# A change to a kernel

A Trainium2 kernel in raw Bass. Each change is traced through the code before it is run; then its result is given, and at the end why.

## The reference

~~~python
import numpy as np
import jax
import jax.numpy as jnp
def _softmax(x, axis=-1):
    return jax.nn.softmax(x, axis=axis)
def _gelu(x):
    return jax.nn.gelu(x, approximate=True)
def _silu(x):
    return jax.nn.silu(x)
def _sigmoid(x):
    return jax.nn.sigmoid(x)
def _layernorm(x, axis=-1, eps=1e-05):
    m = jnp.mean(x, axis=axis, keepdims=True)
    v = jnp.var(x, axis=axis, keepdims=True)
    return (x - m) / jnp.sqrt(v + eps)
def _scatter_add(tgt, idx, src, axis=0):
    return tgt.at[idx].add(src)
def _segment_sum(src, seg, n):
    return jax.ops.segment_sum(src, seg, n)
kernel_name = 'mk_recurrent_d1_jaxref_r8_8d5eb6'
def setup_inputs(seed: int=0):
    np.random.seed(seed)
    _w = jnp.asarray
    def _L0_attn_setup():
        import jax, jax.numpy as jnp
        import numpy as np
        H = 512
        D_IN = 1024
        N = 16
        K = 4
        R = 32
        EPS = 1e-06
        def rms_forward(x, eps=EPS):
            xf = x.astype(jnp.float32)
            var = jnp.mean(xf * xf, axis=-1, keepdims=True)
            return (xf * jax.lax.rsqrt(var + eps)).astype(x.dtype)
        key = jax.random.key(seed)
        ks = jax.random.split(key, 10)
        s = 0.02
        hidden_states = jax.random.normal(ks[0], (2, 128, H), dtype=jnp.float32)
        W_in = jax.random.normal(ks[1], (2 * D_IN, H), dtype=jnp.float32) * s
        conv_w = jax.random.normal(ks[2], (D_IN, K), dtype=jnp.float32) * 0.2
        conv_b = jax.random.normal(ks[3], (D_IN,), dtype=jnp.float32) * 0.02
        W_x = jax.random.normal(ks[4], (R + 2 * N, D_IN), dtype=jnp.float32) * s
        W_dt = jax.random.normal(ks[5], (D_IN, R), dtype=jnp.float32) * s
        b_dt = jax.random.normal(ks[6], (D_IN,), dtype=jnp.float32) * 0.02
        A_log = jnp.log(jnp.broadcast_to(jnp.arange(1, N + 1, dtype=jnp.float32)[None, :], (D_IN, N)))
        D = jnp.ones((D_IN,), dtype=jnp.float32)
        W_out = jax.random.normal(ks[7], (H, D_IN), dtype=jnp.float32) * s
        return {'hidden_states': hidden_states, 'W_in': W_in, 'conv_w': conv_w, 'conv_b': conv_b, 'W_x': W_x, 'W_dt': W_dt, 'b_dt': b_dt, 'A_log': A_log, 'D': D, 'W_out': W_out}
    _L0_attn_in = _L0_attn_setup()
    def _L0_ffn_setup():
        import jax, jax.numpy as jnp
        import numpy as np
        TOP_K = 2
        key = jax.random.key(seed)
        k1, k2, k3 = jax.random.split(key, 3)
        B, S, H, O, E = (32, 1, 512, 512, 8)
        x = jax.random.normal(k1, (B, S, H), dtype=jnp.float32)
        gate_w = jax.random.normal(k2, (H, E), dtype=jnp.float32) * 0.02
        expert_w = jax.random.normal(k3, (E, H, O), dtype=jnp.float32) * 0.02
        return {'x': x, 'gate_w': gate_w, 'expert_w': expert_w}
    _L0_ffn_in = _L0_ffn_setup()
    _d = {'L0_attn_hidden_states': _L0_attn_in['hidden_states'], 'L0_attn_W_in': _L0_attn_in['W_in'], 'L0_attn_conv_w': _L0_attn_in['conv_w'], 'L0_attn_conv_b': _L0_attn_in['conv_b'], 'L0_attn_W_x': _L0_attn_in['W_x'], 'L0_attn_W_dt': _L0_attn_in['W_dt'], 'L0_attn_b_dt': _L0_attn_in['b_dt'], 'L0_attn_A_log': _L0_attn_in['A_log'], 'L0_attn_D': _L0_attn_in['D'], 'L0_attn_W_out': _L0_attn_in['W_out'], 'L0_ffn_gate_w': _L0_ffn_in['gate_w'], 'L0_ffn_expert_w': _L0_ffn_in['expert_w']}
    _x0 = _d['L0_attn_hidden_states']
    _d['L0_attn_hidden_states'] = jax.random.normal(jax.random.fold_in(jax.random.key(seed), 1), (2, 1024, 512), dtype=_x0.dtype)
    del _x0
    return _d
def reference(L0_attn_hidden_states, L0_attn_W_in, L0_attn_conv_w, L0_attn_conv_b, L0_attn_W_x, L0_attn_W_dt, L0_attn_b_dt, L0_attn_A_log, L0_attn_D, L0_attn_W_out, L0_ffn_gate_w, L0_ffn_expert_w):
    def _L0_attn_ref(hidden_states, W_in, conv_w, conv_b, W_x, W_dt, b_dt, A_log, D, W_out):
        import jax, jax.numpy as jnp
        import numpy as np
        H = 512
        D_IN = 1024
        N = 16
        K = 4
        R = 32
        EPS = 1e-06
        def rms_forward(x, eps=EPS):
            xf = x.astype(jnp.float32)
            var = jnp.mean(xf * xf, axis=-1, keepdims=True)
            return (xf * jax.lax.rsqrt(var + eps)).astype(x.dtype)
        b, L, _ = hidden_states.shape
        proj = hidden_states @ W_in.T
        x, gate = (proj[..., :D_IN], proj[..., D_IN:])
        xpad = jnp.pad(x, ((0, 0), (K - 1, 0), (0, 0)))
        xc = conv_b
        for j in range(K):
            xc = xc + conv_w[:, j] * xpad[:, j:j + L, :]
        x = jax.nn.silu(xc)
        ssm = x @ W_x.T
        ts, Bm, Cm = (ssm[..., :R], ssm[..., R:R + N], ssm[..., R + N:])
        ts = rms_forward(ts)
        Bm = rms_forward(Bm)
        Cm = rms_forward(Cm)
        dt = jax.nn.softplus(ts @ W_dt.T + b_dt)
        A = -jnp.exp(A_log.astype(jnp.float32))
        def step(state, inp):
            dt_t, B_t, C_t, u_t = inp
            dA = jnp.exp(dt_t[..., None] * A)
            state = state * dA + (dt_t * u_t)[..., None] * B_t[:, None, :]
            y = jnp.einsum('bdn,bn->bd', state, C_t)
            return (state, y)
        init = jnp.zeros((b, D_IN, N), dtype=jnp.float32)
        xs = (dt.transpose(1, 0, 2), Bm.transpose(1, 0, 2), Cm.transpose(1, 0, 2), x.transpose(1, 0, 2))
        _, ys = jax.lax.scan(step, init, xs)
        y = ys.transpose(1, 0, 2) + x * D
        y = y * jax.nn.silu(gate)
        return y @ W_out.T
    def _L0_ffn_ref(x, gate_w, expert_w):
        import jax, jax.numpy as jnp
        import numpy as np
        TOP_K = 2
        E = expert_w.shape[0]
        gate_logits = jnp.einsum('bsh,he->bse', x, gate_w)
        top_vals, top_idx = jax.lax.top_k(gate_logits, TOP_K)
        probs = jax.nn.softmax(top_vals, axis=-1)
        onehot = jax.nn.one_hot(top_idx, E, dtype=x.dtype)
        w_e = jnp.einsum('bsk,bske->bse', probs, onehot)
        expert_out = jnp.einsum('bsh,eho->bseo', x, expert_w)
        out = jnp.einsum('bseo,bse->bso', expert_out, w_e)
        return out
    x = L0_attn_hidden_states
    xn = _layernorm(x, axis=-1)
    s = _L0_attn_ref(xn, L0_attn_W_in, L0_attn_conv_w, L0_attn_conv_b, L0_attn_W_x, L0_attn_W_dt, L0_attn_b_dt, L0_attn_A_log, L0_attn_D, L0_attn_W_out)
    g = _silu(_L0_ffn_ref(xn, L0_ffn_gate_w, L0_ffn_expert_w))
    x = x + s * g
    return x
_drawn_inputs = setup_inputs
def setup_inputs(seed=0):
    import zlib
    import numpy as np
    out = dict(_drawn_inputs(seed))
    spreads = {'L0_attn_D': (1.0, 0.6)}
    factors = {'L0_attn_W_in': 5.904,
     'L0_attn_conv_w': 5.01,
     'L0_attn_conv_b': 8.0,
     'L0_attn_W_x': 5.56,
     'L0_attn_W_dt': 8.0,
     'L0_attn_b_dt': 8.0,
     'L0_attn_A_log': 8.0,
     'L0_attn_W_out': 5.007,
     'L0_ffn_gate_w': 5.901,
     'L0_ffn_expert_w': 5.058}
    for name, (base, spread) in spreads.items():
        noise = np.random.default_rng([zlib.crc32(name.encode()), seed]).standard_normal(out[name].shape)
        drawn = base * np.exp(spread * noise) if base else spread * noise
        out[name] = jnp.asarray(drawn.astype(out[name].dtype))
    for name, factor in factors.items():
        out[name] = (out[name] * factor).astype(out[name].dtype)
    return out
~~~

## The kernel

This version passes the check below. Parts that the changes do not touch are left out, as marked.

~~~python
from contextlib import ExitStack
import concourse.bass as bass
from concourse import mybir
F32 = mybir.dt.float32
I32 = mybir.dt.int32
ALU = mybir.AluOpType
ACT = mybir.ActivationFunctionType
AX_X = mybir.AxisListType.X
P = 128
BATCH, SEQ, H = 2, 1024, 512
D_IN, N, K, R, E = 1024, 16, 4, 32, 8
TOK = BATCH * SEQ
TC = 512
NCH = TOK // TC
PER_ROW = SEQ // TC
NT = D_IN // P
HK = H // P
TT = TC // P
NG = 4
NQ = N // NG
CH = P // NG
NR = P // CH
UNITS = NR * NQ
# ... lines 24 to 29 stand in the diff
RING = 4
LAST_NORMS = 12
VECTOR_TURNS = (7, 8, 9)
WARM = 26
REP = 16 * NR
RT = SEQ // P
SLOTS = 2 * RT + E - 1
ROWS = SLOTS * P
CONSTS = 2 * P + SLOTS + RT + P + BATCH * (E + 1)
FOUR_QUADS = (4, 6, 20, 22)
POOL_QUADS = {n: (0, 1, 2, 3) if n in FOUR_QUADS else (0, 1, 2) for n in range(TILES) if 2 <= n % (PER_ROW * NT) < 14}
POOL_QUADS[15], POOL_QUADS[30] = (0, 1), (0,)
# ... lines 42 to 48 stand in the diff
    return sum(j not in VECTOR_TURNS for j in range(k))
def vector_turns(k):
    return k - act_turns(k)
def pe_log(k):
    return 2 <= k < TILES and k not in VECTOR_LOG
def pe_logs(k):
    return sum(pe_log(j) for j in range(k))
def slots_at(c, t):
    return SLOT_STEPS[c // PER_ROW].get(NT * (c % PER_ROW) + t, (None, None))
def early_x(c, t):
    return EARLY_X.get(t) if c < NCH - 1 else None
def late_x(c, t):
    return LATE_X.get(t) if c < NCH - 1 else None
def pool_pairs(m):
    return sum(on_pool(k) for k in range(m))
def on_pool(m):
    return m % NQ in POOL_QUADS.get(m // NQ, ())
def dve_pairs(m):
    return m - pool_pairs(m)
def kept_states(m):
    c, rest = divmod(m, NQ * NT)
    kept = 2 * NQ * NT * ((c + 1) // 2)
    return kept + (2 * rest if c % PER_ROW < PER_ROW - 1 else 0)
def scan_moe(nc, x, wx_in, wg_in, wdt_in, wxp, wring, gate_w, means, a_log, conv_w, conv_b, d_skip,
             token_ids, route_consts, bc_dram, rep_rows, xn_rows, xnT_rows, order, slot_rows, s_rows, out):
    with ExitStack() as ctx:
# ... lines 75 to 78 left out
        def sem(name):
            return ctx.enter_context(nc.semaphore(name))
        xnT = sb("xnT", 2, HK, TC)
        w_out = sb("w_out", NT, H)
        drive = sb("drive", RING, NR, TC)
        rep = sb("rep", 2, NR, 2, TC)
# ... lines 85 to 91 left out
        xy = sb("xy", 2, NT, TC)
        gate = sb("gate", TC)
        moe = sb("moe", TT, H)
        b_all, c_all = sb("b_all", NQ, TC), sb("c_all", NQ, TC)
# ... lines 96 to 106 left out
        state = sb("state", NT * UNITS)
        a_neg = sb("a_neg", NT * UNITS)
        cw, cb, dsk = sb("cw", NT * K), sb("cb", NT), sb("dsk", NT)
        ident = sb("ident", P)
        stack = sb("stack", CH)
        diag = sb("diag", P)
# ... lines 113 to 129 left out
        beats = drive[:, RING - 1, 0:2, :].rearrange("p r (t f e) -> p (r t) f e", f=E, e=E)
        consts = spare[3][:, 0:CONSTS]
        before, ones, slot_no = consts[:, 0:P], consts[:, P:2 * P], consts[:, 2 * P:2 * P + SLOTS]
# ... lines 133 to 140 left out
        x_w = drive[:, 0:2, :, :].rearrange("p s r t -> p (s r) t")
        later_xnT = xy[:, 1, :, :].rearrange("p (c k) t -> p c k t", k=HK)
        pair_buf = [x_slot[:, 0, :], xT_slot[:, :, :].rearrange("p k m -> p (k m)"), y_slot[:, :], res[:, :]]
        sc = ps("sc_ps", NR, TC)
        y_ps, x_ps, dt_ps, f_ps = ps("y_ps", TC), ps("x_ps", TC), ps("dt_ps", TC), ps("f_ps", TC)
        pos, count = f_ps[:, 0:P], f_ps[:, P:P + BATCH * E]
        tiles, tile1 = (f_ps[:, lo:lo + BATCH * (E + 1)].rearrange("p (b e) -> p b e", e=E + 1) for lo in (160, 192))
# ... lines 148 to 152 left out
        def x_bank(j):
            return (x_ps[:, :], sc[:, 2, :], sc[:, 3, :])[j % 3] if j < NT else x_ps[:, :]
        def padded(j):
            if j >= NT or j % 3 == 0:
                return x_pad[:, :]
            return drive[:, 1 + j % 3, 0:2, :].rearrange("p r t -> p (r t)")[:, 0:TC + K - 1]
        def first_rows(c, i):
            return moe[:, i, :] if c < NCH - 1 else xy[:, 0, i, :]
        def second_rows(c, i):
            return pair_buf[i] if c < NCH - 1 else xy[:, 0, TT + i, :]
        def out_bank(c, i):
            if c < NCH - 1:
                return x_ps[:, :] if i % 2 == 0 else f_ps[:, :]
            return (x_ps[:, :], dt_ps[:, :], f_ps[:, :], sc[:, 0, :])[i]
        def gate_bank(c, t):
            return x_ps if t == NT - 1 and c < NCH - 1 else dt_ps
        def ssm_bank(c):
            return dt_ps if c == 0 else x_ps
        def mean_bank(c):
            return x_ps if c == 0 else dt_ps
        def residual(c, i):
            return w_ring[:, 1, i, :] if c < NCH - 1 else xnT[:, 0, i, :]
        def turn_bank(k):
            return (sc[:, 0, :], sc[:, 1, :], y_ps[:, :], f_ps[:, :])[k % 4]
        def turned(k):
            c, j = divmod(k, TT)
# ... lines 179 to 195 left out
        s_b = [sem(f"s_b{q}") for q in range(NQ)]
        s_c = [sem(f"s_c{q}") for q in range(NQ)]
# ... lines 198 to 205 left out
        a_exp, a_ok = sem("a_exp"), sem("a_ok")
        dve_link, act_link = sem("dve_link"), sem("act_link")
        ln_v, ln_r = sem("ln_v"), sem("ln_r")
        xn_ok = sem("xn_ok")
        tr_mm, tr_ev, tr_dv = sem("tr_mm"), sem("tr_ev"), sem("tr_dv")
        rs_ok = sem("rs_ok")
        lgT_mm, lgT_ok, lg_mm = sem("lgT_mm"), sem("lgT_ok"), sem("lg_mm")
        lg_d, lg_e = sem("lg_d"), sem("lg_e")
        pick_ok, pos_mm = sem("pick_ok"), sem("pos_mm")
        slot_ok, prob_ok = sem("slot_ok"), sem("prob_ok")
        tok_zero = sem("tok_zero")
        s_zero, s_xn = sem("s_zero"), sem("s_xn")
        s_scat, s_list = [sem(f"s_scat{b}") for b in range(BATCH)], sem("s_list")
        s_gx = [sem(f"s_gx{s}") for s in range(2)]
        xt_mm, xt_ev = sem("xt_mm"), sem("xt_ev")
# ... lines 221 to 227 stand in the diff
        g_mm, g_ok = sem("g_mm"), sem("g_ok")
        ssm_mm, sq_ok, mean_mm = sem("ssm_mm"), sem("sq_ok"), sem("mean_mm")
        ssm_r, dtin_ok = sem("ssm_r"), sem("dtin_ok")
# ... lines 231 to 237 stand in the diff
        low_ok, high_ok, pool_ok = sem("low_ok"), sem("high_ok"), sem("pool_ok")
        sum_ok = sem("sum_ok")
        gated = sem("gated")
        f_mm, f_ev = sem("f_mm"), sem("f_ev")
        moe_ok = sem("moe_ok")
        o_mm, o_mul, o_add = sem("o_mm"), sem("o_mul"), sem("o_add")
        kept_mul, last_add = sem("kept_mul"), sem("last_add")
        x_t = x.rearrange("(n p) h -> n p h", p=P)
        out_t = out.rearrange("(n p) h -> n p h", p=P)
        w_rows = wring.rearrange("e p k m -> (e p) k m")
        block = ctx.enter_context(nc.Block())
        def column(t, q, r):
            return t * UNITS + q * NR + r
        def low_done(eng, m):
            if on_pool(m):
# ... lines 253 to 261 left out
        def _(sp):
# ... lines 263 to 266 left out
            for dst, src in ((a_neg[:, :], a_log), (w_ssm[:, :, :], wxp), (w_gate, gate_w),
                             (cw[:, :], conv_w), (cb[:, :], conv_b), (dsk[:, :], d_skip),
# ... lines 269 to 312 left out
            def spread(k):
                sp.wait_ge(s_dtu, 16 * (k + 1))
                if k >= 2:
                    sp.wait_ge(decay_ok, UNITS * (k - 1))
                    drives_done(sp, NQ * (k - 1))
                for r in range(NR):
# ... lines 319 to 324 left out
            def spread_rows(c, q, k, dst, done):
                rows = bc_dram[c, k:k + N, :].rearrange("(o g q) t -> q o g t", o=1, q=NQ)[q]
                sp.dma_start(dst[:, q, :], rows.broadcast_to([CH, NG, TC])).then_inc(done[q], 16)
            def spread_b(c, q):
                if q == 0:
                    sp.wait_ge(s_bc0, 16 * (c + 1))
                if c:
                    drives_done(sp, NQ * (NT * c - 1) + q + 1)
                spread_rows(c, q, 0, b_all, s_b)
            def spread_c(c, q):
                if c:
                    m = NQ * (NT * c - 1) + q
# ... lines 337 to 346 left out
            def load_kept(c):
                b = c // PER_ROW
# ... lines 349 to 351 left out
            def load_residual(c):
# ... lines 353 to 357 left out
                if c % PER_ROW:
# ... lines 359 to 366 left out
            for q in range(1, NQ):
# ... lines 368 to 370 left out
            for n in range(TILES):
                c, t = divmod(n, NT)
                b, even = c // PER_ROW, c % PER_ROW == 0
# ... lines 374 to 383 left out
                if chunk_end:
                    store_rows(c + 1)
                    for q in range(NQ - 1):
# ... lines 387 to 410 left out
                if chunk_end:
                    spread_b(c + 1, NQ - 1)
# ... lines 413 to 430 left out
        def _(pool):
            pool.memset(ident_i[:, :], 0.0).then_inc(id_zero, 1)
            pool.wait_ge(id_zero, 1)
            pool.affine_select(out=ident[:, :], in_=ident_i[:, :], compare_op=ALU.not_equal, fill=1.0, base=0,
                               pattern=[[-1, P]], channel_multiplier=1).then_inc(id_ok, 1)
            pool.memset(slot_tok[:, :], 0).then_inc(tok_zero, 1)
            def put_in_order(b, lo, hi):
                for k in range(RT * b + lo, RT * b + hi):
# ... lines 439 to 456 left out
            def gather_after(b, j):
                if j is None:
                    return
                if j == 0:
                    if b:
                        pool.wait_ge(comb_ok, TT * (PER_ROW * b - 1) + 1)
# ... lines 463 to 466 left out
            def gather_pairs(c, lo, hi):
                b = c // PER_ROW
                if lo == 0:
                    pool.wait_ge(s_ys, 16 * SLOTS * (b + 1))
                if lo == 0 and c < NCH - 1:
                    pool.wait_ge(s_keep, 16 * TT * (b + 1))
                    pool.wait_ge(comb_ok, TT * c)
                elif lo == 0:
                    pool.wait_ge(o_mm, TT * c)
                for i in range(lo, hi):
# ... lines 477 to 482 left out
            def drives(m):
                n, q = divmod(m, NQ)
                if n >= TILES:
                    return
                c, t = divmod(n, NT)
                if m >= RING:
                    pool.wait_ge(sum_ok, m - RING + 1)
# ... lines 490 to 493 left out
                pool.tensor_tensor(drive[:, m % RING, :, :], rep[:, n % 2, :, 1, :],
                                   b_all[:, q:q + 1, :].broadcast_to([P, NR, TC]), ALU.mult).then_inc(drive_ok, 1)
            def low_products(m):
                n, q = divmod(m, NQ)
                if not on_pool(m):
                    return
                c, t = divmod(n, NT)
                pool.wait_ge(scan_ok, NR * m + 2)
                if c % PER_ROW < PER_ROW - 1:
# ... lines 503 to 505 left out
                pool.tensor_tensor(drive[:, m % RING, 0:2, :], drive[:, m % RING, 0:2, :],
                                   c_all[:, q:q + 1, :].broadcast_to([P, 2, TC]), ALU.mult).then_inc(pool_ok, 1)
            def combine(c, lo, hi):
                for k in range(TT * c + lo, TT * c + hi):
                    i = k - TT * c
                    pool.wait_ge(scaled, 2 * (k + 1))
                    pool.tensor_tensor(moe[:, i, :], moe[:, i, :], pair_buf[i], ALU.add).then_inc(comb_ok, 1)
            def multiply_kept(c, lo, hi):
                b = c // PER_ROW
                pool.wait_ge(s_s, 16 * (b + 1))
                for i in range(lo, hi):
                    pool.wait_ge(moe_ok, TT * c + i + 1)
                    pool.tensor_tensor(moe[:, i, :], w_ring[:, 0, i, :], moe[:, i, :], ALU.mult).then_inc(kept_mul, 1)
            def add_residual(c, i):
                b = c // PER_ROW
                if c % PER_ROW:
# ... lines 522 to 525 left out
                pool.tensor_tensor(moe[:, i, :], moe[:, i, :], residual(c, i), ALU.add).then_inc(o_add, 1)
            pool.wait_ge(rs_ok, 1)
            pool.wait_ge(xn_ok, TT)
            for k in range(TT, LAST_NORMS):
                pool.tensor_scalar(x_in[:, k, :], x_in[:, k, :], mv[:, k, 0:1], nr[:, k:k + 1],
                                   ALU.subtract, ALU.mult).then_inc(xn_ok, 1)
# ... lines 532 to 534 left out
            for h in range(2):
                pool.wait_ge(s_rep[0][h], REP // 2)
                pool.tensor_tensor(drive[:, 0, 2 * h:2 * h + 2, :], rep[:, 0, 2 * h:2 * h + 2, 1, :],
                                   b_all[:, 0:1, :].broadcast_to([P, 2, TC]), ALU.mult).then_inc(drive_ok if h else first_half, 1)
            drives(1)
            for n in range(TILES):
                c, t = divmod(n, NT)
                b, even = c // PER_ROW, c % PER_ROW == 0
# ... lines 543 to 546 left out
                drives(NQ * n + 2)
                low_products(NQ * n)
# ... lines 549 to 556 left out
                drives(NQ * n + 3)
                low_products(NQ * n + 1)
# ... lines 559 to 569 left out
                if chunk_end:
                    low_products(NQ * n + 2)
                drives(NQ * n + 4)
                if chunk_end:
                    low_products(NQ * n + 3)
                else:
                    low_products(NQ * n + 2)
# ... lines 577 to 585 left out
                drives(NQ * n + 5)
                if not chunk_end:
                    low_products(NQ * n + 3)
# ... lines 589 to 598 left out
        def _(act):
# ... lines 600 to 607 left out
            def copy_transposed(tiles):
                for k in tiles:
                    act.wait_ge(tr_mm, k + 1)
                    act.copy(*turned(k)).then_inc(tr_ev, 1)
            def copy_x(j):
                c, t = divmod(j, NT)
# ... lines 614 to 617 left out
                pad = halo[:, t, :] if c % PER_ROW else no_halo[:, :]
                act.activation(padded(j)[:, 0:K - 1], pad, ACT.Copy).then_inc(pad_ok, 1)
                act.wait_ge(x_mm, j + 1)
                act.copy(padded(j)[:, K - 1:], x_bank(j)).then_inc(x_ev, 1)
                act.wait_ge(pad_ok, j + 1)
                act.wait_ge(x_ev, j + 1)
                act.activation(x_bank(j), padded(j)[:, 0:TC], ACT.Identity, scale=cw[:, t * K:t * K + 1],
                               bias=cb[:, t:t + 1]).then_inc(tap_ok, 1)
                act.activation(halo[:, t, :], padded(j)[:, TC:TC + K - 1], ACT.Copy).then_inc(halo_ok, 1)
            def silu_x(j):
                c, t = divmod(j, NT)
                act.wait_ge(conv_ok, j + 1)
                act.activation(xy[:, c % 2, t, :], xy[:, c % 2, t, :], ACT.Silu).then_inc(x_ok, 1)
            act.wait_ge(ln_v, 1)
            link(act.activation(nl[:, 0:TT], nv[:, 0:TT], ACT.Ln))
            act.activation(nr[:, 0:TT], nl[:, 0:TT], ACT.Exp, scale=-0.5).then_inc(ln_r, 1)
# ... lines 634 to 640 left out
            act.activation(nr[:, TT:], nl[:, TT:], ACT.Exp, scale=-0.5).then_inc(ln_r, 1)
# ... lines 642 to 651 left out
            def exponent(k):
                act.wait_ge(dt_mm, k + 1)
                if k:
                    act.wait_ge(dt_ok, k)
                act.activation(t_e[:, :], dt_ps[:, :], ACT.Abs).then_inc(abs_ok, 1)
                act.wait_ge(abs_ok, k + 1)
                act.activation(t_e[:, :], t_e[:, :], ACT.Exp, scale=-1.0).then_inc(exp_ok, 1)
                if pe_log(k):
                    act.activation(dt_ps[:, :], dt_ps[:, :], ACT.Relu).then_inc(relu_ok, 1)
            def logarithm(k):
                act.wait_ge(exp_ok, k + 1)
                act.activation(t_w[:, :], t_e[:, :], ACT.Identity, bias=1.0).then_inc(w_ok, 1)
                act.activation(t_l[:, :], t_e[:, :], ACT.Ln, bias=1.0).then_inc(ln_ok, 1)
                if pe_log(k):
                    act.wait_ge(w_ok, k + 1 + pe_logs(k))
                    act.activation(t_w[:, :], t_w[:, :], ACT.Identity, scale=-1.0, bias=1.0).then_inc(w_ok, 1)
            def softplus(k):
                exponent(k)
                logarithm(k)
            def keep_dt(k):
# ... lines 672 to 678 stand in the diff
                if c % PER_ROW == PER_ROW - 1:
                    return
                lo = column(t, q, 2 * h)
                if h == 0 and on_pool(m):
                    last = drive[:, m % RING, 0:2, TC - 1]
                else:
                    last = sc[:, 2 * h:2 * h + 2, TC - 1]
                act.activation(state[:, lo:lo + 2], last, ACT.Copy).then_inc(state_ok, 1)
            def decays(m, h):
                n, q = divmod(m, NQ)
                if n >= TILES:
                    return
                t = n % NT
                if m:
                    if h:
                        act.wait_ge(high_ok, m)
                    elif on_pool(m - 1):
                        act.wait_ge(scan_ok, NR * (m - 1) + 2)
# ... lines 697 to 699 left out
                    if (m - 1) // (NQ * NT) % PER_ROW < PER_ROW - 1:
# ... lines 701 to 703 left out
                for r in (2 * h, 2 * h + 1):
                    lo = column(t, q, r)
                    act.activation(sc[:, r, :], rep[:, n % 2, r, 0, :], ACT.Exp,
                                   scale=a_neg[:, lo:lo + 1]).then_inc(decay_ok, 1)
            def copy_slot_T(b, j):
# ... lines 709 to 714 left out
                if b and j == 0:
                    act.wait_ge(comb_ok, TT * (PER_ROW * b - 1) + 2)
                act.copy(xT_slot[:, :, :], f_ps[:, :].rearrange("p (k t) -> p k t", k=HK)).then_inc(xt_ev, 1)
            def copy_slot_y(b, j):
# ... lines 719 to 724 left out
                if b and j == 0:
                    act.wait_ge(comb_ok, TT * (PER_ROW * b - 1) + 3)
                act.copy(y_slot[:, :], f_ps[:, :]).then_inc(f_ev, 1)
            def store_slot(b, j):
                if j is None:
                    return
                m = SLOTS * b + j
                act.wait_ge(f_ev, m + 1)
                act.dma_start(slot_rows[b][P * j:P * (j + 1), :], y_slot[:, :]).then_inc(s_ys, 16)
            def copy_out(c, i):
                act.wait_ge(o_mm, TT * c + i + 1)
                if c:
                    act.wait_ge(s_out[i], 16 * c)
                act.copy(moe[:, i, :], x_ps[:, :]).then_inc(s_ev, 1)
            def store_out(c, i):
                b = c // PER_ROW
                act.wait_ge(s_ev, TT * b + i + 1)
                act.dma_start(s_rows[b][P * i:P * (i + 1), :], moe[:, i, :]).then_inc(s_keep, 16)
# ... lines 743 to 755 stand in the diff
                if n:
                    act.wait_ge(gated, n)
                act.activation(gate[:, :], gate_bank(c, t)[:, :], ACT.Silu).then_inc(g_ok, 1)
            def scale_pairs(c, lo, hi):
                if c == 0 and lo == 0:
                    act.wait_ge(prob_ok, 1)
                for i in range(lo, hi):
                    k = TT * c + i
                    act.wait_ge(s_pair[i], 16 * 2 * (c + 1))
                    for rows, prob in ((first_rows(c, i), p1), (second_rows(c, i), p2)):
                        act.activation(rows, rows, ACT.Copy, scale=prob[:, k:k + 1]).then_inc(scaled, 1)
            def silu_moe(c, lo, hi):
                if c < NCH - 1:
                    act.wait_ge(comb_ok, TT * c + hi)
                    rows = moe[:, lo:hi, :]
                else:
                    act.wait_ge(comb_last, hi)
                    rows = xy[:, 0, lo:hi, :]
                act.activation(rows, rows, ACT.Silu).then_inc(moe_ok, hi - lo)
            def rms(c):
                act.wait_ge(ssm_mm, c + 1)
                if c:
                    act.wait_ge(dt_ok, NT * c)
                act.activation(t_e[0:SSM, :], ssm_bank(c)[0:SSM, :], ACT.Square).then_inc(sq_ok, 1)
            def rms_root(c):
                act.wait_ge(mean_mm, c + 1)
                link(act.activation(t_w[0:SSM, :], mean_bank(c)[0:SSM, :], ACT.Ln, bias=eps[0:SSM, 0:1]))
                act.activation(t_w[0:SSM, :], t_w[0:SSM, :], ACT.Exp, scale=-0.5).then_inc(ssm_r, 1)
# ... lines 784 to 789 left out
            act.copy(logit_T[:, :], f_ps[:, :]).then_inc(lgT_ok, 1)
# ... lines 791 to 798 left out
            for n in range(TILES):
                c, t = divmod(n, NT)
                m = NQ * n
                b, even = c // PER_ROW, c % PER_ROW == 0
                first_slot, second_slot = slots_at(c, t)
                left_slot = slots_at((n - 1) // NT, (n - 1) % NT)[1] if n else None
                early, late, left = early_x(c, t), late_x(c, t), late_x(c, t - 1)
                chunk_end = t == NT - 1 and c < NCH - 1
                rms_tile = t == NT - 2 and c < NCH - 1
                if n:
                    decays(m, 1)
                if chunk_end:
                    softplus(n + 1)
                elif t < NT - 1:
                    keep_dt(n + 1)
                if (c and even and t == 1) or (not even and t == NT - 1):
                    scale_pairs(c - 1, 2, TT)
# ... lines 816 to 822 stand in the diff
                if not even and t in (1, 2):
                    store_out(c - 1, 2 * t - 1)
                decays(m + 1, 0)
                if chunk_end:
                    keep_dt(n + 1)
                    keep_rows(n + 1)
# ... lines 829 to 834 stand in the diff
                if left is not None:
                    silu_x(NT * (c + 1) + left)
                if early is not None:
                    silu_x(NT * (c + 1) + early)
                silu_gate(n)
                if c and even and t == 1:
                    silu_moe(c - 1, 0, TT)
                act.preload_act_table_set(LNEXP)
                decays(m + 2, 1)
                if not even and t == NT - 1:
                    act.preload_act_table_set(SILU)
                    silu_moe(c - 1, 0, TT)
                    act.preload_act_table_set(LNEXP)
                copy_slot_y(b, first_slot)
                if late is not None:
                    copy_x(NT * (c + 1) + late)
# ... lines 851 to 872 left out
        def _(dve):
# ... lines 874 to 878 left out
            def newton(v, r, t):
                link(dve.tensor_tensor(t, v, r, ALU.mult))
                link(dve.tensor_tensor(t, t, r, ALU.mult))
                link(dve.tensor_scalar(t, t, -0.5, 1.5, ALU.mult, ALU.add))
                link(dve.tensor_tensor(r, r, t, ALU.mult))
# ... lines 884 to 895 left out
            def variances(lo, hi):
                dve.wait_ge(dve_link, links[0])
                for k in range(lo, hi):
# ... lines 899 to 901 left out
                dve.tensor_scalar(nv[:, lo:hi], mv[:, lo:hi, 1], LN_EPS, None, ALU.add).then_inc(ln_v, 1)
            def normalise(tiles):
                for k in tiles:
                    dve.tensor_scalar(x_in[:, k, :], x_in[:, k, :], mv[:, k, 0:1], nr[:, k:k + 1],
                                      ALU.subtract, ALU.mult).then_inc(xn_ok, 1)
            def roots(count, lo, hi):
                dve.wait_ge(ln_r, count)
                newton(nv[:, lo:hi], nr[:, lo:hi], nt_[:, lo:hi])
# ... lines 910 to 914 left out
            link(dve.tensor_reduce(stack[:, :], ident[:, :].rearrange("p (c g) -> p c g", g=NG), AX_X, ALU.add))
            dve.sem_inc(stack_ok, 1)
            per_chunk, per_row, by_expert = "p (c j) e -> p c j e", "p (b j) e -> p b j e", "p (b e j) -> p b j e"
            def route_ranks():
                dve.wait_ge(lg_mm, 1)
                link(dve.tensor_copy(logit[:, :, :].rearrange(per_chunk, j=TT),
                                     y_ps[:, :].rearrange("p (j c f) -> p c j f", c=NCH, f=CH)[:, :, :, 0:E]))
# ... lines 922 to 932 left out
                link(dve.tensor_reduce(rank[:, :, :].rearrange("p t e -> p (t e)"),
                                       beats.rearrange("p t f e -> p (t f) e"), AX_X, ALU.add))
                ranks = rank[:, :, :].rearrange(per_row, j=RT)
                link(dve.tensor_scalar(both.rearrange(by_expert, e=E, j=RT), ranks, 2.0, None, ALU.is_le))
                link(dve.tensor_tensor_scan(so_far, goes_on, both, 0.0, ALU.mult, ALU.add))
# ... lines 938 to 943 left out
            def route_rows():
# ... lines 945 to 948 left out
                link(dve.tensor_reduce(tiles[:, :, 1:], over.rearrange("p (b e) j -> p b e j", e=E), AX_X, ALU.add))
                for to in (tile0, tile1):
                    dve.tensor_tensor_scan(to.rearrange("p b e -> p (b e)"), row_on, tiles.rearrange("p b e -> p (b e)"), 0.0,
                                           ALU.mult, ALU.add).then_inc(dve_link, 1)
                    links[0] += 1
                dve.wait_ge(dve_link, links[0])
                for b in range(BATCH):
                    part = pos.rearrange("p (b e j) -> p b e j", e=E, j=RT)[:, b, :, :]
                    link(dve.tensor_tensor(row_of.rearrange("p (b e j) -> p b e j", e=E, j=RT)[:, b, :, :], part,
                                           tile0[:, b, 0:E].rearrange("p (e o) -> p e o", o=1).broadcast_to([P, E, RT]), ALU.add))
# ... lines 959 to 963 left out
                link(dve.tensor_tensor(sel, picks, row_of.rearrange("p (o s) -> p o s", o=1).broadcast_to([P, 2, P]), ALU.mult))
                dve.tensor_reduce(row_ps.rearrange("p (g j) -> p g j", j=RT), sel.rearrange("p k (b e j) -> p (k b) j e", b=BATCH, j=RT), AX_X, ALU.add).then_inc(dve_link, 1)
                dve.tensor_reduce(e_no, past.rearrange("p b j e -> p (b j) e"), AX_X, ALU.add).then_inc(dve_link, 1)
                links[0] += 2
                dve.wait_ge(dve_link, links[0])
                dve.tensor_scalar(rows[:, :], row_ps, float(P), None, ALU.mult).then_inc(dve_link, 1)
                dve.tensor_scalar(e_row[:, :], e_no, float(P), None, ALU.mult).then_inc(dve_link, 1)
# ... lines 971 to 973 left out
            def route_weights():
                dve.wait_ge(lg_e, 1)
                link(dve.tensor_tensor(sel, picks, weight.rearrange("p (o s) -> p o s", o=1).broadcast_to([P, 2, P]), ALU.mult))
                link(dve.tensor_reduce(e_both.rearrange("p k (b j) -> p (k b) j", j=RT), sel.rearrange("p k (b e j) -> p (k b) j e", b=BATCH, j=RT),
                                       AX_X, ALU.add))
                link(dve.tensor_reduce(r1, e_both.rearrange("p k t -> p t k"), AX_X, ALU.add))
                link(dve.reciprocal(r1, r1))
                link(dve.tensor_tensor(p1[:, :], e1, r1, ALU.mult))
                dve.tensor_tensor(p2[:, :], e2, r1, ALU.mult).then_inc(prob_ok, 1)
            def convolve(j):
                c, t = divmod(j, NT)
# ... lines 985 to 990 left out
                for k in range(1, K):
                    tap = dve.scalar_tensor_tensor(out=x_bank(j) if k < K - 1 else xy[:, c % 2, t, :], in0=padded(j)[:, k:k + TC],
                                                   scalar=cw[:, t * K + k:t * K + k + 1], in1=x_bank(j),
                                                   op0=ALU.mult, op1=ALU.add)
# ... lines 995 to 1000 left out
            dve.tensor_scalar(a_neg[:, :], a_neg[:, :], -1.0, None, ALU.mult).then_inc(a_ok, 1)
# ... lines 1002 to 1007 left out
            roots(2, TT, NCH * TT)
            dve.sem_inc(rs_ok, 1)
            for t in range(3, NT):
                convolve(t)
            dve.wait_ge(xn_ok, LAST_NORMS)
            normalise(range(LAST_NORMS, NCH * TT))
            for k in VECTOR_TURNS:
                dve.wait_ge(tr_mm, k + 1)
                dve.tensor_copy(*turned(k)).then_inc(tr_dv, 1)
            def times_x(k):
                c, t = divmod(k, NT)
                if pe_log(k):
                    dve.wait_ge(log_mm, pe_logs(k + 1))
                else:
                    dve.wait_ge(sp_ok, k + 1 - pe_logs(k))
# ... lines 1023 to 1028 stand in the diff
                link(dve.scalar_tensor_tensor(out=dt_ps[:, :], in0=dt_ps[:, :], scalar=0.0, in1=t_e[:, :],
                                              op0=ALU.max, op1=ALU.add))
                link(dve.scalar_tensor_tensor(out=dt_ps[:, :], in0=t_w[:, :], scalar=-1.0, in1=dt_ps[:, :],
                                              op0=ALU.add, op1=ALU.subtract))
                dve.tensor_tensor(dt_ps[:, :], t_l[:, :], dt_ps[:, :], ALU.subtract).then_inc(sp_ok, 1)
                times_x(k)
            def scans(m, h):
                n, q = divmod(m, NQ)
                c, t = divmod(n, NT)
                if m == 0 and h == 0:
                    dve.wait_ge(first_half, 1)
                elif m == 0 or h == 0:
                    drives_done(dve, m + 1)
# ... lines 1042 to 1053 stand in the diff
                c, t = divmod(n, NT)
                dve.wait_ge(scan_ok, NR * m + 2 * h + 2)
                if t == 0:
                    dve.wait_ge(s_c[q], 16 * (c + 1))
                dve.tensor_tensor(drive[:, m % RING, 2 * h:2 * h + 2, :], sc[:, 2 * h:2 * h + 2, :],
                                  c_all[:, q:q + 1, :].broadcast_to([P, 2, TC]),
                                  ALU.mult).then_inc(high_ok if h else low_ok, 1)
            def low(m):
                scans(m, 0)
                if not on_pool(m):
                    products(m, 0)
            def high(m):
                scans(m, 1)
                products(m, 1)
            def gate_tile(n):
                c, t = divmod(n, NT)
                dve.wait_ge(sum_ok, NQ * (n + 1))
                dve.wait_ge(g_ok, n + 1)
                dve.tensor_tensor(xy[:, c % 2, t, :], y_ps[:, :], gate[:, :], ALU.mult).then_inc(gated, 1)
            def combine_last(lo, hi):
                c = NCH - 1
                for i in range(lo, hi):
                    k = TT * c + i
                    dve.wait_ge(scaled, 2 * (k + 1))
                    dve.tensor_tensor(first_rows(c, i), first_rows(c, i), second_rows(c, i), ALU.add).then_inc(comb_last, 1)
            def out_tile(c, i):
# ... lines 1080 to 1082 left out
                dve.tensor_tensor(first_rows(c, i), out_bank(c, i), first_rows(c, i), ALU.mult).then_inc(o_mul, 1)
            def add_residual_last(i):
                c = NCH - 1
                dve.wait_ge(o_mul, TT * (c // PER_ROW) + i + 1)
                dve.wait_ge(s_res[c], 16)
                dve.tensor_tensor(first_rows(c, i), first_rows(c, i), residual(c, i), ALU.add).then_inc(last_add, 1)
            def rms(c):
                dve.wait_ge(ssm_r, c + 1)
                r, mean, tmp = t_w[0:SSM, :], mean_bank(c)[0:SSM, :], t_l[0:SSM, :]
                link(dve.scalar_tensor_tensor(out=mean, in0=mean, scalar=RMS_EPS, in1=r, op0=ALU.add, op1=ALU.mult))
                link(dve.tensor_tensor(mean, mean, r, ALU.mult))
                link(dve.scalar_tensor_tensor(out=tmp, in0=mean, scalar=-3.0, in1=r, op0=ALU.add, op1=ALU.mult))
# ... lines 1095 to 1097 left out
                dve.scalar_tensor_tensor(out=dt_in[0:SSM, :], in0=tmp, scalar=-0.5, in1=ssm_bank(c)[0:SSM, :],
                                         op0=ALU.mult, op1=ALU.mult).then_inc(dtin_ok, 1)
# ... lines 1100 to 1108 left out
            for n in range(TILES):
                c, t = divmod(n, NT)
                m = NQ * n
# ... lines 1112 to 1114 left out
                even = c % PER_ROW == 0
# ... lines 1116 to 1157 left out
        def _(pe):
            pe.wait_ge(id_ok, 1)
            def transposes(tiles):
                for k in tiles:
# ... lines 1162 to 1164 left out
                    for h in range(HK):
                        last = pe.transpose(turn_bank(k)[:, P * h:P * (h + 1)], x_in[:, k, P * h:P * (h + 1)],
                                            ident[:, :])
# ... lines 1168 to 1174 left out
            def turn_logits():
                pe.wait_ge(lgT_ok, 1)
                for j in range(TT):
                    last = pe.transpose(y_ps[:, P * j:P * (j + 1)], logit_T[:, P * j:P * (j + 1)], ident[:, :])
# ... lines 1179 to 1185 left out
            def project_x(j, w):
                c, t = divmod(j, NT)
# ... lines 1188 to 1191 left out
            def next_x(j):
                c, t = divmod(j, NT)
# ... lines 1194 to 1197 left out
                if t == 0:
# ... lines 1199 to 1201 left out
                    if c >= 2 and c % PER_ROW == 0:
                        pe.wait_ge(s_ev, TT * (c // PER_ROW))
                    elif c >= 2:
                        pe.wait_ge(o_mul, TT * (c // PER_ROW))
                project_x(j, lambda h: w_x[:, h, :])
            def add_ssm(c, t):
                pe.wait_ge(x_ok, NT * c + t + 1)
                mm = pe.matmul(ssm_bank(c)[0:SSM, :], w_ssm[:, t, :], xy[:, c % 2, t, :], start=(t == 0), stop=(t == NT - 1))
# ... lines 1210 to 1215 left out
            def step_sizes(k):
                c, t = divmod(k, NT)
                if t == 0:
                    pe.wait_ge(dtin_ok, c + 1)
                if k:
                    pe.wait_ge(dt_ok, k)
                    pe.wait_ge(dt_cp, k)
# ... lines 1223 to 1225 left out
                pe.matmul(dt_ps[:, :], w_dt[:, t, :], dt_in[:, :], start=True, stop=True).then_inc(dt_mm, 1)
            def add_log(k):
# ... lines 1228 to 1232 left out
                pe.matmul(dt_ps[:, :], ident[:, :], t_e[:, :], start=False, stop=False, skip_group_check=True)
                pe.matmul(dt_ps[:, :], ident[:, :], t_w[:, :], start=False, stop=False, skip_group_check=True)
                pe.matmul(dt_ps[:, :], ident[:, :], t_l[:, :], start=False, stop=True, skip_group_check=True).then_inc(log_mm, 1)
            def gate_in(n):
                c, t = divmod(n, NT)
# ... lines 1238 to 1242 left out
                else:
                    pe.wait_ge(dt_ok, min(n + 2, TILES))
                    pe.wait_ge(dt_cp, min(n + 2, TILES))
# ... lines 1246 to 1249 left out
            def turn_slot(b, j):
# ... lines 1251 to 1255 left out
                    pe.wait_ge(f_ev, m)
                if b and j == 0:
                    pe.wait_ge(o_mul, TT * b)
                for h in range(HK):
                    last = pe.transpose(f_ps[:, P * h:P * (h + 1)], x_slot[:, m % 2, P * h:P * (h + 1)], ident[:, :])
                last.then_inc(xt_mm, 1)
            def expert(b, j):
                if j is None:
                    return
                m = SLOTS * b + j
                loads = ((SLOTS + 1) // 2 if j % 2 == 0 else SLOTS // 2) * b + j // 2 + 1
                pe.wait_ge(s_wr[j % 2], 16 * loads)
                pe.wait_ge(xt_ev, m + 1)
                for h in range(HK):
                    last = pe.matmul(f_ps[:, :], xT_slot[:, h, :], w_ring[:, j % 2, h, :],
# ... lines 1271 to 1287 stand in the diff
                if k == 0:
                    pe.wait_ge(s_wo, 16 * 2)
                pe.wait_ge(gated, NT * c + hi)
                if c % PER_ROW == 0 and lo == 0:
                    if i == 0:
                        pe.wait_ge(g_ok, NT * (c + 1))
                    else:
                        pe.wait_ge(s_ev, TT * b + i)
                elif c % PER_ROW and c < NCH - 1:
                    if i == 0:
                        pe.wait_ge(g_ok, NT * (c + 1))
                    elif i == 1:
                        pe.wait_ge(f_ev, SLOTS * (b + 1))
                    else:
                        pe.wait_ge(o_mul, TT * b + i - 1)
                elif c == NCH - 1 and lo == 0:
# ... lines 1304 to 1311 left out
                bank = x_ps[:, :] if c % PER_ROW == 0 else out_bank(c, i)
                for t in range(lo, hi):
                    last = pe.matmul(bank, xy[:, c % 2, t, P * i:P * (i + 1)], w_out[:, t, :],
# ... lines 1315 to 1317 left out
            for _ in range(WARM):
                pe.matmul(y_ps[:, 0:P], ident[:, :], ident[:, :], start=True, stop=True)
# ... lines 1320 to 1346 left out
            for n in range(TILES):
                c, t = divmod(n, NT)
                m = NQ * n
                b, even = c // PER_ROW, c % PER_ROW == 0
# ... lines 1351 to 1362 left out
                skip(n)
# ... lines 1364 to 1415 left out
def kernel(**inputs):
# ... lines 1417 to 1428 left out
    for lo, count in ((0, R), (R, N), (R + N, N)):
        mean_w[lo:lo + count, lo:lo + count] = 1.0 / count
# ... lines 1431 to 1440 left out
    arrays = {
# ... lines 1442 to 1449 left out
        "a_log": v["A_log"].reshape(NT, NR, CH, NG, NQ).transpose(2, 3, 0, 4, 1).reshape(P, NT * UNITS),
# ... lines 1451 to 1471 left out
~~~

## The check

Each version is built for the chip and then run in the instruction-level simulator with its race detector on. The run must end, and the outputs must be finite and agree with the reference within bounds. A version can fail by a data race, a semaphore race, a deadlock, NaN or inf, wrong values, a read of memory that it has not written, or a refusal by the build. The simulator fills memory that was never written with NaN and refuses most reads of bytes that still belong to an earlier tile.

## Change 1, to the kernel above

~~~diff
--- before.py
+++ after.py
@@ -24,6 +24,7 @@
 SSM = R + 2 * N
 ONES_ROW = 64
 RMS_EPS, LN_EPS = 1e-6, 1e-5
+RESET = 1e34
 LNEXP, SILU = "natural_log_exp_and_others", "silu_and_others"
 TILES = NCH * NT
 QUADS = NQ * TILES
@@ -42,7 +43,7 @@
 SLOT_STEPS = ({2: (0, 1), 3: (2, 3), 4: (4, 5), 5: (6, 7), 6: (8, 9), 7: (10, 11), 8: (12, None), 9: (13, 14), 10: (15, 16), 11: (17, 18), 12: (19, 20), 13: (21, 22)},
               {2: (None, 0), 3: (1, 2), 4: (3, 4), 5: (5, 6), 6: (7, 8), 7: (9, 10), 8: (11, 12), 9: (13, 14), 10: (15, 16), 11: (17, 18), 12: (19, 20), 13: (21, 22)})
 LATE_PUTS = [(2, 0), (2, 2), (11, 2), (12, 0), (12, 2), (13, 0), (13, 2), (13, 3)]
-VECTOR_LOG = (0, 1, 2, 3, 4, 5, 7, 8, 10, 11, 12, 16, 17, 18, 19, 21, 23, 24, 26, 27, 28, 29, 31)
+VECTOR_LOG = (0, 1, 4, 5, 7, 8, 10, 11, 12, 18, 21, 23, 24, 26, 27)
 EARLY_X = {3: 1, 4: 3, 5: 5, 6: 7}
 LATE_X = {2: 0, 3: 2, 4: 4, 5: 6}
 def act_turns(k):
@@ -221,7 +222,7 @@
         s_ys = sem("s_ys")
         s_pair = [sem(f"s_pair{i}") for i in range(TT)]
         scaled, comb_ok, comb_last = sem("scaled"), sem("comb_ok"), sem("comb_last")
-        diag_ok, skip_mm = sem("diag_ok"), sem("skip_mm")
+        diag_ok, skip_ok = sem("diag_ok"), sem("skip_ok")
         x_mm, x_ev = sem("x_mm"), sem("x_ev")
         pad_ok, tap_ok, halo_ok = sem("pad_ok"), sem("tap_ok"), sem("halo_ok")
         conv_ok, x_ok = sem("conv_ok"), sem("x_ok")
@@ -231,7 +232,7 @@
         dt_mm = sem("dt_mm")
         abs_ok, exp_ok, ln_ok = sem("abs_ok"), sem("exp_ok"), sem("ln_ok")
         relu_ok, w_ok, log_mm = sem("relu_ok"), sem("w_ok"), sem("log_mm")
-        sp_ok, dt_ok, dt_cp = sem("sp_ok"), sem("dt_ok"), sem("dt_cp")
+        sp_ok, dt_ok, dt_cp, reset_ok = sem("sp_ok"), sem("dt_ok"), sem("dt_cp"), sem("reset_ok")
         decay_ok, drive_ok, scan_ok = sem("decay_ok"), sem("drive_ok"), sem("scan_ok")
         state_ok = sem("state_ok")
         first_half = sem("first_half")
@@ -672,7 +673,8 @@
                 act.wait_ge(dt_ok, k + 1)
                 if k:
                     act.wait_ge(s_dtu, 16 * k)
-                act.copy(dt, dt_ps[:, :]).then_inc(dt_cp, 1)
+                skip = 0 if k // NT % PER_ROW else 1
+                act.copy(dt[:, skip:], dt_ps[:, skip:]).then_inc(dt_cp, 1)
             def keep_states(m, h):
                 n, q = divmod(m, NQ)
                 c, t = divmod(n, NT)
@@ -743,13 +745,18 @@
             def keep_rows(k):
                 act.wait_ge(dt_cp, k + 1)
                 act.wait_ge(dt_ok, k + 1)
+                act.wait_ge(reset_ok, k // (PER_ROW * NT) + 1)
                 if k >= 2:
                     rep_landed(act, k - 2)
                 act.dma_start(rep_rows[k % 2], dtu[:, :, :].rearrange("p k t -> p (k t)")).then_inc(s_dtu, 16)
-            def diagonal(n):
-                if n:
-                    act.wait_ge(skip_mm, n)
-                act.activation(diag[:, :], ident[:, :], ACT.Copy, scale=dsk[:, n % NT:n % NT + 1]).then_inc(diag_ok, 1)
+            def diagonal():
+                act.activation(diag[:, :], ident[:, :], ACT.Copy, scale=dsk[:, 0:1]).then_inc(diag_ok, 1)
+            def skip(n):
+                if n == 0:
+                    return
+                c, t = divmod(n, NT)
+                act.wait_ge(gated, n)
+                act.activation(y_ps[:, :], xy[:, c % 2, t, :], ACT.Copy, scale=dsk[:, t:t + 1]).then_inc(skip_ok, 1)
             def silu_gate(n):
                 c, t = divmod(n, NT)
                 act.wait_ge(g_mm, n + 1)
@@ -816,7 +823,8 @@
                 copy_slot_y(b, left_slot)
                 if not even and t in (1, 2):
                     copy_out(c - 1, 2 * t - 1)
-                diagonal(n)
+                if n == 0:
+                    diagonal()
                 if t < NT - 1:
                     keep_rows(n + 1)
                 store_slot(b, left_slot)
@@ -829,6 +837,7 @@
                 if early is not None:
                     copy_x(NT * (c + 1) + early)
                 decays(m + 1, 1)
+                skip(n)
                 copy_slot_T(b, first_slot)
                 decays(m + 2, 0)
                 act.preload_act_table_set(SILU)
@@ -1023,6 +1032,8 @@
                 dve.wait_ge(x_ok, k + 1)
                 if k:
                     dve.wait_ge(s_dtu, 16 * k)
+                if t == 0 and c % PER_ROW == 0:
+                    dve.memset(dt[:, 0:1], RESET).then_inc(reset_ok, 1)
                 dve.tensor_tensor(u, dt_ps[:, :], xy[:, c % 2, t, :], ALU.mult).then_inc(dt_ok, 1)
             def step_sizes(k):
                 dve.wait_ge(ln_ok, k + 1)
@@ -1042,12 +1053,19 @@
                 follows = c % PER_ROW > 0
                 if follows:
                     dve.wait_ge(state_ok, kept_states(m - NQ * NT) + h + 1)
+                if not follows:
+                    pair = sc[:, 2 * h:2 * h + 2, :].rearrange("p r t -> p (r t)")
+                    drives = drive[:, m % RING, 2 * h:2 * h + 2, :].rearrange("p r t -> p (r t)")
+                    dve.wait_ge(decay_ok, NR * m + 2 * h + 2)
+                    dve.tensor_tensor_scan(drives if h == 0 and on_pool(m) else pair, pair, drives, 0.0,
+                                           ALU.mult, ALU.add).then_inc(scan_ok, 2)
+                    return
                 for r in (2 * h, 2 * h + 1):
                     lo = column(t, q, r)
                     to = drive[:, m % RING, r, :] if h == 0 and on_pool(m) else sc[:, r, :]
                     dve.wait_ge(decay_ok, NR * m + r + 1)
                     dve.tensor_tensor_scan(to, sc[:, r, :], drive[:, m % RING, r, :],
-                                           state[:, lo:lo + 1] if follows else 0.0,
+                                           state[:, lo:lo + 1],
                                            ALU.mult, ALU.add).then_inc(scan_ok, 1)
             def products(m, h):
                 n, q = divmod(m, NQ)
@@ -1271,17 +1289,17 @@
                                      start=(h == 0), stop=(h == HK - 1))
                 last.then_inc(f_mm, 1)
             def skip(n):
-                c, t = divmod(n, NT)
-                pe.wait_ge(diag_ok, n + 1)
                 if n:
-                    pe.wait_ge(gated, n)
-                pe.matmul(y_ps[:, :], diag[:, :], xy[:, c % 2, t, :], start=True, stop=False).then_inc(skip_mm, 1)
+                    pe.wait_ge(skip_ok, n)
+                    return
+                pe.wait_ge(diag_ok, 1)
+                pe.matmul(y_ps[:, :], diag[:, :], xy[:, 0, 0, :], start=True, stop=False)
             def sums(m):
                 low_done(pe, m)
                 pe.wait_ge(high_ok, m + 1)
                 for r in range(NR):
                     last = pe.matmul(y_ps[CH * r:CH * (r + 1), :], stack[:, :], drive[:, m % RING, r, :],
-                                     start=False, stop=(m % NQ == NQ - 1))
+                                     start=False, stop=(m % NQ == NQ - 1), skip_group_check=m >= NQ)
                 last.then_inc(sum_ok, 1)
             def out_tile(c, i, lo=0, hi=NT):
                 k, b = TT * c + i, c // PER_ROW
~~~

### Trace

1. Hunks in diff order:
 - `RESET = 1e34` is a new constant.
 - `VECTOR_LOG` shrinks, so `pe_log` is now true for 2, 3, 6, 9, 13 to 17, 19, 20, 22, 25 and 28 to 31.
 - Semaphore `skip_mm` becomes `skip_ok`, and `reset_ok` is new.
 - `keep_dt` copies from column 1 in even chunks.
 - `keep_rows` gains a wait on `reset_ok`.
 - `diagonal` runs once. ACT `skip(n)` writes `y_ps` for n≥1 and is called after `decays(m + 1, 1)`.
 - `times_x` memsets `dt[:, 0:1]`.
 - `scans` fuses two 512-column scans into one of 1024 where `follows` is false.
 - PE `skip` only waits for n≥1, and `sums` sets `skip_group_check` for m≥4.

2. Column 0 of `dt`. At k=0 the memset writes it. `keep_dt` for k=0..7 writes only `dt[:, 1:]`, so the constant stays for all eight tiles. k=8..15 copy all 512 columns. k=16 memsets again, after `dve.wait_ge(s_dtu, 16 * k)` = 256, by which the row DMAs of k=0..15 have landed. The DMA of k=15 had itself waited for `dt_cp` 16, so the older ACT write is ordered too. k=24 overwrites column 0 only after `s_dtu` 384.

3. `reset_ok` values: k=0..15 need 1 and k=16..31 need 2. Memset number 2 is in `times_x(16)`, before `keep_rows(16)`. ACT's copy and the memset touch disjoint columns. `u` is computed from `dt_ps`, not from `dt`, so the drives keep the true step size.

4. Does 1e34 give a clean zero? `a_neg` is -exp(8·ln n), from -1 to -4.3e9. The product with `scale` runs from -1e34 to about -4.3e43, which is past fp32 range and becomes -inf inside ACTIVATE. The Trainium skill, on ScalarE LUTs, says exp maps -inf to +0, and a large negative input goes to the low end. The value written is therefore 0 for every state. No infinity is stored, because 1e34 itself is finite in `dtu` and `rep`.

5. Fused scan. `pair` is `sc[:, 2h:2h+2, :]`, 1024 contiguous fp32 over two banks, and `products` already reads that span. At element 512 the state is 0·prev + drive, which equals a fresh start, since prev is finite. At element 0 it is 0·0 + drive, also right. The last columns that `keep_states` takes sit at the same addresses. There is one PSUM input and one SBUF input.

6. Waits of the fused scan. `decay_ok, NR*m + 2h + 2` covers both banks, and ACT issues decays in the order (m,0), (m,1), (m+1,0). At m=0, h=0 `first_half` covers drive rows 0 and 1, which is all that half reads. `scan_ok` rises by 2 at completion. The printed waits `NR*m + 2` and `NR*m + 2h + 2` hit the same totals as before. Increments above 1 on a compute instruction already exist in `silu_moe`.

7. `y_ps` accumulation. Could `start=False` after an ACT write overwrite the seed instead of adding? The Trainium skill, on PSUM, says engine writes leave `has_written` alone and a matmul adds where the bit is set. PE `skip(0)` writes 128×512 with `start=True` and sets every bit. No later printed matmul on `y_ps` in the main loop uses start. From m=4 on, `sums` adds to the seed, and `skip_group_check=m >= NQ` is true for exactly those. The seed survives.

8. `y_ps` conflicts. ACT `skip(n)` waits for `gated` n, and `gate_tile(n-1)` had waited for `sum_ok` 4n, so neither DVE nor PE is in the bank. PE waits for `skip_ok` n before `sums(4n)`. For n=1: gated 1, skip_ok 1, sums(4). For n=31: 31 each. DVE reads again only after `sum_ok` 4(n+1).

9. `xy` read by ACT. `silu_x(n)` wrote it on the same queue, which alone is not enough. `keep_dt(n)`, earlier on ACT, waits for `dt_ok` n+1, and DVE gave that after `x_ok` n+1, so the write has completed. The overwrite by `gate_tile(n)` follows `sum_ok`, hence `skip_ok` n. Both directions are ordered. The fp32 ACT output to PSUM is legal.

10. Log path. `w_ok` waits for `k + 1 + pe_logs(k)`: at k=2 ACT gives 3, then the wait is 3. At k=3 pe_logs is 1, the first increment makes 5 and the wait is 5. `sp_ok` at k=4 needs 5-2=3, from k=0, 1 and 4. `dt_ps` bits come from the `start=True` projection, and Relu precedes the added terms. `t_e` is reused only after `dt_ok` k.

11. Deadlock over moved waits. For t<7, `keep_dt(n+1)` already preceded `diagonal(n)`, and PE `skip(n)` waited for that, so `add_log(n+1)` was already forced ahead of PE `skip(n)`. Among what is new between them are `decays(m+1, 1)`, which needs DVE `high(m)`, and `copy_x(early)`, which needs `x_mm`. At n=15 `keep_dt(16)` lies before ACT `skip(15)`, and k=16 now needs `add_log(16)`. The PE places of `next_x` and `add_log` are left out.

12. DVE side of the same question. ACT's `silu_gate(n)` already waited for `gated` n ahead of `decays(m + 2, 1)`. The wait now also comes ahead of `decays(m + 2, 0)`. It stalls only if `gate_tile(n-1)` stands after `low(m+2)`, and that DVE loop is left out. Since `sums(m)` hangs on `gated` n, a late place there would be odd, but no printed line settles it.

13. Removed waits. PE's `diag_ok` n+1 is replaced for n≥1 by `skip_ok` n, later on the same ACT queue. The `skip_mm` wait protected `diag`, which is now written once. PE's direct `gated` wait is implied by `skip_ok`.

14. Weighing: values, counts and bank ordering close on printed lines. The riskiest new access is ACT's write of `y_ps`, closed by `act.wait_ge(gated, n)` and `pe.wait_ge(skip_ok, n)`. What remains is a possible cycle through unprinted PE or DVE order at the early projections or at k=16. No printed line shows one, so a pass is forecast.

Verdict before the run: it passes the check (chance of passing: 77 in 100).

### Result

The version produced NaN or inf.

~~~text
NonfiniteError: dt.float32@rep_set:[[8192, 128], [1, 512]]_scaled_and_biased has 96 nonfinite elements, 0.146484375%
~~~

## Trying a fix

The message names `rep`, scaled and biased: the input to `Exp` in `decays`, before the table lookup. `a_neg` is `-exp(8·ln n)`, or -n^8, with n = 4g + q + 1 for group g of `NG`. At q = 0, n is 1, 5, 9 and 13. `RESET = 1e34` times 5^8 = 390625 is 3.9e39, past fp32's 3.4e38, while n = 1 stays finite. Three groups of `CH` = 32 partitions, one column each, give the 96 elements, 0.146484375% of 128 × 512. Step 4 saw the infinity but took exp's zero as enough; the intermediate itself is refused. The constant must be large enough that exp(-RESET) is zero, yet below 3.4e38 / 16^8, about 7.9e28. The one definition serves both `reset_ok` memsets, so changing it mends every tile and quad.

~~~diff
--- before.py
+++ after.py
@@ -25,5 +25,5 @@
 ONES_ROW = 64
 RMS_EPS, LN_EPS = 1e-6, 1e-5
-RESET = 1e34
+RESET = 1e20
 LNEXP, SILU = "natural_log_exp_and_others", "silu_and_others"
 TILES = NCH * NT
~~~

With 1e20 the products run from -1e20 at n = 1 to about -4.3e29 at n = 16. All are finite and all still give an exponential of zero, so both rows and both halves of each fused scan start afresh. No wait, count or address changes. The run stopped at an early decay, so a later fault, in the unprinted PE or DVE order or in the seeded `y_ps` sums, may still have been hidden. Chance of passing: 87 in 100.

The patched version passed the check.

The pass confirms that the overflow of the product was the only obstacle; it was not run on a chip. The patch removes the overflow itself, not the report of it, and gives up nothing: column reset, fused scans and ACT seed all stay. That the message belongs to q = 0 and an "early decay" is only likely: q = 1 and q = 2 also give three overflowing groups of 32. No other place needs mending.

## Why change 1 failed

The deciding rule comes from the message: no nonfinite value may arise even between an activation's scale and its function. Before the change, `rep` carried only true step sizes there, whose products with `a_neg` stayed finite in the passing run, and even chunks started each scan from 0.0, with no sentinel. The Trainium skill's page on ScalarE activation LUTs gives exp of -inf after the affine as 0, measured, so by that page only the checker objects here. Not run on a chip.

The trace in hindsight. Step 4 had the decisive arithmetic and drew the wrong conclusion from it. It computed products "to about -4.3e43, which is past fp32 range and becomes -inf inside ACTIVATE", then closed with "No infinity is stored". It assumed that only stored values are judged. The check does say that "the outputs must be finite", but its list of failures names "NaN or inf" without limiting it to the outputs.

The question left unasked was whether the constant had to be that large, since any product far enough below zero already makes exp return 0. The patched version keeps every other line of the change and passes. Step 14 then said that the values close, and put the remaining risk on a cycle, although step 4 already held a certain overflow in a tile's column 0. The pass of the patched version shows no such cycle. The recounts in steps 3 and 10 hold.

To carry over. When a sentinel constant is fed through an activation's scale, multiply it by the largest scale the inputs can give, add any bias, and require the result itself to be finite in fp32, even where the function maps -inf to a clean 0.
